# A change to a kernel

A Trainium2 kernel in raw Bass. Each change is traced through the code before it is run; then its result is given, and at the end why.

## The inputs

From the reference program:

~~~python
kernel_name = 'mk_flamingo_gated_d2_seqx_r8_3fe86b'
~~~

The reference program's inputs, by name, type and shape:

~~~text
x: float32 [16, 128, 256]
ctx_2048: float32 [16, 128, 256]
itok_BxS_0_1023: int32 [16, 128]
g_xattn: float32 [2]
g_ffn: float32 [2]
L0_xattn_ssm_kernel: float32 [16, 256]
L0_xattn_D: float32 [16]
L0_ffn_Wr: float32 [16, 256]
L0_ffn_bias: float32 [16]
L0_ffn_Wg: float32 [16, 256, 128]
L0_ffn_Wu: float32 [16, 256, 128]
L0_ffn_Wd: float32 [16, 128, 256]
L0_ffn_sWg: float32 [256, 128]
L0_ffn_sWu: float32 [256, 128]
L0_ffn_sWd: float32 [128, 256]
L1_xattn_W_kvc: float32 [256, 64]
L1_xattn_W_dq: float32 [256, 96]
L1_xattn_W_uq: float32 [96, 2048]
L1_xattn_W_qr: float32 [96, 1024]
L1_xattn_W_uk: float32 [64, 2048]
L1_xattn_W_kr: float32 [64, 64]
L1_xattn_W_uv: float32 [64, 2048]
L1_xattn_W_o: float32 [2048, 256]
L1_ffn_w1: float32 [682, 256]
L1_ffn_w3: float32 [682, 256]
L1_ffn_w2: float32 [256, 682]
~~~

## The kernel

This version passes the check below. Parts that the changes do not touch are left out, as marked.

~~~python
import concourse.bass as bass
from concourse import mybir
from contextlib import ExitStack
B, S, D = 16, 128, 256
NT = 16
DK = D // 128
E, I = 16, 128
NH0, HD0 = 16, 8
NB = 47
H, HD, KVC, QC, R = 16, 128, 64, 96, 64
HID = 682
NC = (HID + 127) // 128
LAST = HID - (NC - 1) * 128
NPAIR = HD0 * (HD0 + 1) // 2
PA = 21
PB = NPAIR - PA
LN_EPS = 1e-5
W_EPS = 1e-9
NEG = -1e30
LOOKBACK = 8
FFN_ROWS = (26, 27)
FFN_ABS = 8
FFN_SCALE = 11
TERNARY = (13, 14, 15, 20, 21, 22)
DVE_SUM = 256
EARLY = 10
GU_BANKS, Y_BANKS = (2, 5), (3, 4)
UP_BANKS = ((0, 1), (3, 4))
DOWN_BANKS = ((2, 5), (0, 1), (3, 4), (6, 7))
HALVES = 10
SUMS_DVE = (0, 1)
PARTNER = [(i + 16) % 32 for i in range(32)]
SCALE = 1.0 / (HD + R) ** 0.5
C_ID, C_COS, C_SIN, C_K4 = 0, 128, 256, 384
C_TRI, C_THR, C_IOTA, C_BLK, C_UP = 512, 768, 784, 800, 800 + NB
C_J = C_UP + 128
C_B = C_J + HD0
C_TOK = C_B + B
NCF = C_TOK + NT
def flamingo_kernel(nc, x, ctxd, segT, gates, ssm, ssmD, WrT, rbias, Wg, Wu, Wd, sWg, sWu, sWd,
                    Wkvc, Wdq, WuqT, Wqr, WukT, Wkr, WuvT, Wo, w1T, w3T, w2T, constf, out):
    f32, bf16, i32, u32 = mybir.dt.float32, mybir.dt.bfloat16, mybir.dt.int32, mybir.dt.uint32
    ALU = mybir.AluOpType
    ACT = mybir.ActivationFunctionType
    AX = mybir.AxisListType.X
    def diag(d):
        return (d * HD0 - d * (d - 1) // 2) * B
    ctx = ExitStack()
    with ctx:
        def sb(name, shape, dt=f32):
            return ctx.enter_context(nc.sbuf_tensor(name, shape, dt))
        def sem(name):
            return ctx.enter_context(nc.semaphore(name))
        cf = sb("cf", [128, NCF])
        cb = sb("cb", [128, 384], bf16)
        ident, cosT, sinT = cf[:, C_ID:C_ID + 128], cf[:, C_COS:C_COS + 128], cf[:, C_SIN:C_SIN + 128]
        identb, trib, placeb = cb[:, 0:128], cb[:, 128:256], cb[:, 256:384]
        onesb = sb("onesb", [128, 128], bf16)
        onesf = sb("onesf", [128, 128])
        X = sb("X", [128, NT, D])
        XN = sb("XN", [128, NT, D])
        CT = sb("CT", [128, DK, NT, 128])
        QT = sb("QT", [128, DK, NT, 128])
        WE = sb("WE", [128, (DK * E * 2 * I) + E * D])
        WGU = WE[:, 0:DK * E * 2 * I].rearrange("p (k e c) -> p k e c", k=DK, e=E)
        WD = WE[:, DK * E * 2 * I:].rearrange("p (e d) -> p e d", e=E)
# ... lines 67 to 70 left out
        gt = sb("gt", [128, 4])
        tg = sb("tg", [128, 4])
        WN = sb("WN", [QC, H // 2, 2, KVC])
        WRA, WRS = (WE[0:QC, lo:lo + 1024].rearrange("p (m a c) -> p m a c", m=H // 2, a=2) for lo in (9216, 10240))
        R2 = sb("R2", [128, 1536])
        CW = sb("CW", [128, H // 2, D])
# ... lines 77 to 90 left out
        small = sb("small", [128, 64])
# ... lines 92 to 99 left out
        AR = sb("AR", [128, 15872])
        def ar(lo, n):
            return AR[:, lo:lo + n]
        T = ar(0, 4096).rearrange("p (h l) -> p h l", h=NH0)
        kv = ar(8192, 2 * DK * NPAIR * B).rearrange("p (u k n) -> p u k n", u=2, k=DK)
# ... lines 105 to 110 left out
        RT = ar(6144, 2048)
        SG = 8192
# ... lines 113 to 134 left out
        Q = WE[:, 0:2048].rearrange("p (u h n) -> p u h n", u=2, h=2)
        P = WE[:, 2048:4096].rearrange("p (u i k) -> p u i k", u=2, i=8)
        PT = WE[:, 4096:6144].rearrange("p (u i k) -> p u i k", u=2, i=8)
# ... lines 138 to 141 left out
        OT = [v.rearrange("p (m b q) -> p m b q", m=H // 2, b=4) for v in (CTf, QTf)]
# ... lines 143 to 166 left out
        PSt = ctx.enter_context(nc.psum_tensor("PS", [128, 8, 512], f32))
        def bank(k, n=1):
            return PSt[:, k, :] if n == 1 else PSt[:, k:k + n, :]
        Xn = nc.dram_tensor("Xn", [NT * 128, D], f32, kind="Internal").ap()
        YG = nc.dram_tensor("YG", [NB * 128, D], f32, kind="Internal").ap()
        Z = nc.dram_tensor("Z", [NH0, 384], f32, kind="Internal").ap()
        Xm = nc.dram_tensor("Xm", [B, S, D], f32, kind="Internal").ap()
# ... lines 174 to 190 left out
        s.ident_in = sem("ident_in")
        s.zk_d = sem("zk_d")
        s.zk_out = sem("zk_out")
        s.const = sem("const")
# ... lines 195 to 214 left out
        s.small = sem("small")
        s.rstd1 = sem("rstd1")
        s.xn1 = sem("xn1")
        s.x_xp = sem("x_xp")
        s.x_T = sem("x_T")
        s.tg_ready = sem("tg_ready")
# ... lines 221 to 224 left out
        s.res1 = sem("res1")
# ... lines 226 to 265 left out
        s.kv_first = sem("kv_first")
# ... lines 267 to 270 left out
        s.prod_ready = sem("prod_ready")
# ... lines 272 to 308 left out
        s.ln1_stats = sem("ln1_stats")
# ... lines 310 to 322 left out
        ctx_in = [s.ctx0, s.ctx1, s.ctx2, s.ctx3]
        x_in = [s.x0, s.x1, s.x2, s.x3]
        yg_out = [s.yg0, s.yg1, s.yg2, s.yg3]
        def rope_sums(u, a):
            on_dve = u in SUMS_DVE
            earlier = [v for v in range(u) if (v in SUMS_DVE) == on_dve]
            count = sum(1 if v < HALVES else 2 for v in earlier)
            return (s.q_rd if on_dve else s.q_r), count + (1 if u < HALVES else a + 1)
        block = ctx.enter_context(nc.Block())
        @block.sync
        def _(sp):
            def rows_in(c):
                sp.dma_start(X[:, 4 * c:4 * c + 4, :], x[:, 4 * c:4 * c + 4, :]).then_inc(x_in[c], 16)
            def context_in(c):
                sp.dma_start(CT[:, :, 4 * c:4 * c + 4, :], ctxd[:, :, 4 * c:4 * c + 4, :]).then_inc(ctx_in[c], 16)
            def toeplitz_in(c):
                src = bass.AP(Z.tensor, 384 * 4 * c, [[1, 128], [384, 4], [1, 256]])
                sp.dma_start(T[:, 4 * c:4 * c + 4, :], src).then_inc(toep[c], 16)
# ... lines 341 to 343 left out
            rows_in(0)
            sp.dma_start(ident, constf[:, C_ID:C_ID + 128]).then_inc(s.ident_in, 16)
            sp.wait_ge(s.zk_d, 1)
            sp.dma_start(Z, zk[:, :]).then_inc(s.zk_out, 16)
# ... lines 348 to 354 left out
            context_in(2)
            sp.dma_start(cf[:, C_ID + 128:], constf[:, C_ID + 128:]).then_inc(s.const, 16)
            toeplitz_in(2)
            context_in(3)
# ... lines 359 to 375 left out
            for t in range(NT):
                if t < NT - 1:
                    sp.wait_ge(s.xn2, t + 1)
                else:
                    sp.wait_ge(s.xn2_last, 1)
                sp.dma_start(Xn[t * 128:(t + 1) * 128, :], XN[:, t, :]).then_inc(s.xn_out, 16)
            sp.wait_ge(s.out_ready, NT)
            for dst, src in ((uqT, WuqT), (ukT, WukT), (uvT, WuvT), (wo, Wo)):
                sp.dma_start(dst, src.rearrange("(h p) c -> p h c", p=128)).then_inc(s.ab_w, 16)
            for m in range(NB):
# ... lines 386 to 394 left out
                if m == 20:
                    sp.wait_ge(s.xm_out, 4 * HD0 * 16)
                if m >= 20 and m % 3 == 2 and (m - 20) // 3 < 8:
                    c = (m - 20) // 3
# ... lines 399 to 414 left out
        def _(act):
            act.dma_start(CT[:, :, 0:4, :], ctxd[:, :, 0:4, :]).then_inc(ctx_in[0], 16)
            act.dma_start(gt[:, :], gates.unsqueeze(0).to_broadcast([128, 4])).then_inc(s.small, 16)
            def normalise(t, signal):
                nc.scalar.activation(XN[:, t, :], X[:, t, :], ACT.Identity, bias=shift[:, t:t + 1],
                                     scale=rstd[:, t:t + 1]).then_inc(signal, 1)
            def squares(h):
                act.wait_ge(ctx_in[h // 4], 16)
                if h >= 2:
                    act.wait_ge(s.y_ready, h - 1)
                nc.scalar.activation(kv[:, h % 2, :, 0:HD0 * B], CT[:, :, h, :], ACT.Square).then_inc(s.kv_sq, 1)
            squares(0)
            squares(1)
            for c in range(5):
                if c < 4:
                    act.wait_ge(s.rstd1, 4 * c + 4)
                    for t in range(4 * c, 4 * c + 4):
                        normalise(t, s.xn1)
                if c >= 1:
                    for u in (2 * c - 2, 2 * c - 1):
                        act.wait_ge(s.x_xp, u + 1)
                        nc.scalar.activation(QT[:, :, 2 * u:2 * u + 2, :].rearrange("p k t n -> p t k n"),
                                             bank(6 + u % 2).rearrange("p (t k n) -> p t k n", t=2, k=DK), ACT.Copy).then_inc(s.x_T, 1)
                        if u == 1 or u == 4:
                            squares((2, 3)[u // 4])
            act.wait_ge(s.small, 16)
            nc.scalar.activation(tg[:, :], gt[:, :], ACT.Tanh).then_inc(s.tg_ready, 1)
            def shared_parts(g):
                act.wait_ge(s.sh_up, g + 1)
                nc.scalar.activation(shs[:, g, :], bank(UP_BANKS[g % 2][0]), ACT.Silu)
                if g >= 2:
                    act.wait_ge(s.sh_h, g - 1)
                nc.scalar.activation(shu[:, g % 2, :], bank(UP_BANKS[g % 2][1]), ACT.Copy).then_inc(s.sh_copied, 1)
            for t in range(NT):
                if t + 4 < NT:
                    squares(t + 4)
                if t < NT - 2:
                    act.wait_ge(s.rstd2, t + 1)
                    normalise(t, s.xn2)
                if t == NT - 3:
                    act.wait_ge(s.rstd2, t + 2)
                    normalise(t + 1, s.xn2)
                if 2 <= t < NT - 2:
                    act.wait_ge(s.res1, t + 3)
                    nc.scalar.activation(QT[:, :, t - 2, :], bank(6 + t % 2)[:, 256:512].rearrange("p (k n) -> p k n", k=DK),
                                         ACT.Copy).then_inc(s.xn2_T, 1)
            act.wait_ge(s.xn2_xp, 1)
            nc.scalar.activation(QT[:, :, 12:14, :], bank(5).rearrange("p (t k n) -> p k t n", t=2, k=DK), ACT.Copy).then_inc(s.xn2_T, 1)
            for i in range(2):
                act.wait_ge(s.xn2_xp, 2 + i)
                nc.scalar.activation(QT[:, :, 14 + i, :], bank(6 + i)[:, 0:256].rearrange("p (k n) -> p k n", k=DK), ACT.Copy).then_inc(s.xn2_T, 1)
            shared_parts(0)
            act.wait_ge(s.max_sub, 1)
            L = RT[:, 0:256]
# ... lines 469 to 472 left out
            for n in range(NB + 2):
                if n < NB:
# ... lines 475 to 477 left out
                    nc.scalar.activation(xgT[:, n % 2, :, :], bank(n % 2)[:, 0:256].rearrange("p (k t) -> p k t", k=DK),
                                         ACT.Copy).then_inc(s.xg_T, 1)
                m = n - 1
                if 0 <= m < NB:
# ... lines 482 to 486 left out
                if m >= 0:
                    act.wait_ge(s.y_blk, m + 1)
                    if m >= 4:
                        act.wait_ge(yg_out[m % 4], 16 * (m // 4))
                    nc.scalar.activation(yb[:, m % 4, :], bank(Y_BANKS[m % 2])[:, 0:D], ACT.Copy).then_inc(s.y_sb, 1)
            def latent(g, c):
                if c < 2:
                    act.wait_ge(s.xn3_xp, 2 * g + c + 1)
                    nc.scalar.activation(xbT[:, :, c * 256:(c + 1) * 256], bank(4 if g else 4 + c).rearrange("p (k n) -> p k n", k=DK),
                                         ACT.Copy).then_inc(s.xn3_T, 1)
                    if g == 0:
                        act.wait_ge(s.qc_ready if c else s.qc_first, 1)
                        nc.scalar.activation(qc[0][:, 256 * c:256 * c + 256], bank(2 + c)[0:QC, 0:256],
                                             ACT.Copy).then_inc(s.qc_sb if c else s.qc_left, 1)
                else:
                    act.wait_ge(s.qc_ready, g + 1)
                    nc.scalar.activation(qc[g % 2], bank(4)[0:QC, :], ACT.Copy).then_inc(s.qc_sb, 1)
            def q_nope(u):
                act.wait_ge(s.proj_n, u + 1)
                if u >= 2:
                    act.wait_ge(s.s_ready, 2 * u - 2)
                if u < HALVES:
                    nc.scalar.activation(Q[:, u % 2, 0, :], bank(2), ACT.Copy).then_inc(s.q_n, 1)
                    return
                nc.scalar.activation(Q[0:64, u % 2, 0, :], bank(2)[0:64, :], ACT.Copy)
                nc.scalar.activation(Q[64:128, u % 2, 1, :], bank(2)[64:128, :], ACT.Copy).then_inc(s.q_n, 1)
            act.wait_ge(s.ab_w, 8 * 16)
            nc.scalar.activation(Wkrs[:, :], Wkrs[:, :], ACT.Copy, scale=SCALE).then_inc(s.kr_w, 1)
            act.wait_ge(s.slots, 1)
            nc.scalar.activation(expsum[:, :], second[:, :], ACT.Exp)
            for c in range(4):
                act.wait_ge(s.kc_ready, c + 1)
                nc.scalar.activation(K01[0:64, :, 32 * c:32 * c + 32].rearrange("p b s -> p s b"),
                                     bank(c % 2)[0:64, :].rearrange("p (s b) -> p s b", b=B), ACT.Copy).then_inc(s.kc_sb, 1)
            for c in range(2):
                if c:
                    act.wait_ge(s.kr_ready, 2)
                    nc.scalar.activation(kr1, bank(1), ACT.Copy).then_inc(s.kr1_sb, 1)
                act.wait_ge(s.ab_ready, c + 1)
                nc.scalar.activation(WN[:, 4 * c:4 * c + 4, :, :], bank(4 + c)[0:QC, :].rearrange("p (m a c) -> p m a c", a=2, c=KVC),
                                     ACT.Copy, scale=SCALE).then_inc(s.ab_sb, 1)
            for c in range(4):
                act.wait_ge(s.cw_ready, c + 1)
                nc.scalar.activation(CW[:, 2 * c:2 * c + 2, :], bank(6 + c % 2).rearrange("p (m d) -> p m d", m=2),
                                     ACT.Copy).then_inc(s.cw_sb, 1)
            latent(0, 0)
            for c in range(2):
                act.wait_ge(s.kt_ready, c + 1)
                nc.scalar.activation(KVr[:, 8 * c:8 * c + 8, :], bank(6 + c).rearrange("p (b c) -> p b c", b=8), ACT.Copy).then_inc(s.kt_sb, 1)
            def split_rows(g, t):
                act.wait_ge(s.xn4_xp, 2 * g + t + 1)
                if g >= 2:
                    act.wait_ge(s.up_ready, NC * (g - 1))
                nc.scalar.activation(xp[g % 2][0][:, :, t * 256:(t + 1) * 256],
                                     bank(t if g else 4).rearrange("p (k n) -> p k n", k=DK), ACT.Copy).then_inc(s.split_hi, 1)
            latent(0, 1)
            q_nope(0)
            for u in range(34):
# ... lines 545 to 559 left out
                if 1 <= u < 33:
                    act.wait_ge(s.p_xp, u)
                    if u >= 3:
                        act.wait_ge(s.pv_ready, u - 2)
                    nc.scalar.activation(PT[:, (u - 1) % 2], bank(5, 2).rearrange("p a (i q) -> p (a i) q", i=4), ACT.Copy).then_inc(s.pt_sb, 1)
                if u >= 2:
                    act.wait_ge(s.pv_ready, u - 1)
                    if u - 2 >= 16:
                        act.wait_ge(s.op_ready, 8 * ((u - 2) // 8 - 1))
                    nc.scalar.activation(OT[(u - 2) // 8 % 2][:, (u - 2) % 8, :, :], bank(7).rearrange("p (b q) -> p b q", b=4),
                                         ACT.Copy).then_inc(s.ot_ready, 1)
                if g < 3 and m in (2, 4, 5):
                    latent(g + 1, (2, 4, 5).index(m))
                if u in FFN_ROWS:
                    split_rows(0, FFN_ROWS.index(u))
                if FFN_ABS <= u < FFN_ABS + 3:
                    i, w = u - FFN_ABS, (w1f, w3f, w2f)[u - FFN_ABS]
                    act.wait_ge(s.w_ffn, 64)
                    w = w.rearrange("p k n -> p (k n)")
                    nc.scalar.activation(wtmp[:, 0:w.shape[1]], w, ACT.Abs, accum_out=small[:, 32 + i:33 + i]).then_inc(s.abs_sum, 1)
                    act.wait_ge(s.abs_sum, i + 1)
            for n in range(4 * NC):
# ... lines 582 to 586 left out
                nc.scalar.activation(sl[0:m, n % 2, :], bank(2 + 2 * (n % 2))[0:m, :], ACT.Silu,
                                     scale=small[0:m, 40:41]).then_inc(s.up_silu, 1)
                act.wait_ge(s.g_ready, n + 1)
                if g >= 2 and c == 0:
                    act.wait_ge(s.dn_ready, 4 * (g - 1))
                nc.scalar.activation(gs[g % 2][0][0:m, c, :], gg[0:m, n % 2, :], ACT.Copy).then_inc(s.g_hi, 1)
                if c in (1, 2) and g < 3:
                    split_rows(g + 1, c - 1)
        @block.tensor
        def _(pe):
            mm = nc.tensor.matmul
            tr = nc.tensor.transpose
            pe.wait_ge(s.ident_in, 16)
            def transpose_rows(u):
                pe.wait_ge(s.xn1, 2 * u + 2)
                if u >= 2:
                    pe.wait_ge(s.x_T, u - 1)
                for t in range(2):
                    for k in range(DK):
                        ins = tr(bank(6 + u % 2)[:, (2 * t + k) * 128:(2 * t + k + 1) * 128],
                                 XN[:, 2 * u + t, k * 128:(k + 1) * 128], ident)
                ins.then_inc(s.x_xp, 1)
            def conv(h):
                if h == 0:
                    pe.wait_ge(s.kv_first, 1)
                else:
                    pe.wait_ge(s.kv_ready, h)
                pe.wait_ge(s.kv_sq, h + 1)
                if h % 4 == 0:
                    pe.wait_ge(toep[h // 4], 16)
                if h >= 2:
                    pe.wait_ge(s.prod_raw, h - 1)
                p = 3 * (h % 2)
                for lo, dst, n0, n in ((0, bank(p)[:, 0:PA * B], 0, PA * B), (0, bank(p + 2)[:, 0:PB * B], PA * B, PB * B),
                                       (1, bank(p + 1)[:, 0:PA * B], 0, PA * B),
                                       (1, bank(p + 2)[:, PB * B:2 * PB * B], PA * B, PB * B)):
                    for k in range(lo + 1):
                        ins = mm(dst, T[:, h, (lo - k) * 128:(lo - k + 1) * 128], kv[:, h % 2, k, n0:n0 + n],
                                 start=(k == 0), stop=(k == lo))
                ins.then_inc(s.y_ready, 1)
            def token_sum(t):
                pe.wait_ge(s.prod_ready, t + 1)
                if t == 0:
                    pe.wait_ge(s.x_T, NT // 2)
                if t >= 2:
                    pe.wait_ge(s.res1, t - 1)
                if t >= 6:
                    pe.wait_ge(s.xn2_T, t - 5)
                if t >= 4:
                    pe.wait_ge(s.xn2, t - 3)
                    for k in range(DK):
                        tr(bank(6 + t % 2)[:, 256 + k * 128:256 + (k + 1) * 128], XN[:, t - 4, k * 128:(k + 1) * 128], ident)
                for k, slots in enumerate(((0, 1, 2, 3), (0, 1, 2, 3, 6, 7))):
                    for i in slots:
                        ins = mm(bank(6 + t % 2)[:, k * 128:(k + 1) * 128], prod[:, t % 2, k, i * 128:(i + 1) * 128], ident,
                                 start=(i == 0), stop=(i == slots[-1]), is_transpose=True)
                ins.then_inc(s.out_ready, 1)
            def shared_up(g, c):
                if g >= 2:
                    pe.wait_ge(s.sh_copied, g - 1)
                for k in range(DK):
                    ins = mm(bank(UP_BANKS[g % 2][c]), sWgu[:, k, c, :], QT[:, k, 4 * g:4 * g + 4, :].rearrange("p t n -> p (t n)"),
                             start=(k == 0), stop=(k == DK - 1))
                if c:
                    ins.then_inc(s.sh_up, 1)
            def logits(lo, hi):
                for t in range(lo, hi):
                    for k in range(DK):
                        ins = mm(bank(2)[:, t * E:(t + 1) * E], QT[:, k, t, :], Wr[:, k, :], start=(k == 0), stop=(k == DK - 1))
                return ins
            for h in range(NT + 1):
                if h < NT:
                    conv(h)
                else:
                    pe.wait_ge(s.shared_w, 5 * 16)
                    pe.wait_ge(s.xn2_T, EARLY)
                    pe.wait_ge(s.prod_raw, NT - 1)
                    logits(0, EARLY).then_inc(s.lg_ready, 1)
                for u in ((0, 1, 2, 3), (4, 5, 6, 7))[h] if h < 2 else ():
                    transpose_rows(u)
                if h >= 1:
                    token_sum(h - 1)
            def shared_down(g):
                pe.wait_ge(s.sh_h, g + 1)
                for t in range(4):
                    ins = mm(bank(DOWN_BANKS[g][t // 2])[:, (t % 2) * 256:(t % 2 + 1) * 256], shs[:, g, t * 128:(t + 1) * 128], sWdn[:, :],
                             start=True, stop=True)
                ins.then_inc(s.sh_dn, 1)
            def turn_rows(t, b3, lo):
                for k in range(DK):
                    ins = tr(bank(b3)[:, lo + k * 128:lo + (k + 1) * 128], XN[:, t, k * 128:(k + 1) * 128], ident)
                return ins
# ... lines 679 to 682 left out
            pe.wait_ge(s.xn2, 15)
            pe.wait_ge(s.res1, NT - 1)
            turn_rows(14, 6, 0).then_inc(s.xn2_xp, 1)
            pe.wait_ge(s.xn2_T, 12)
            logits(EARLY, 12)
            shared_up(0, 0)
            pe.wait_ge(s.xn2_last, 1)
            pe.wait_ge(s.res1, NT)
            turn_rows(15, 7, 0).then_inc(s.xn2_xp, 1)
            pe.wait_ge(s.xn2_T, 14)
# ... lines 693 to 724 left out
            def spread():
                pe.wait_ge(s.spread, 1)
                pe.wait_ge(s.sh_res, 4)
                for v in range(4):
                    ins = mm(bank(6)[:, v * B:(v + 1) * B], SP4[:, v, :], cf[:, C_B:C_B + B], start=True, stop=True)
                ins.then_inc(s.spread_ps, 1)
# ... lines 731 to 733 left out
            for n in range(NB + 2):
# ... lines 735 to 759 left out
                if 0 <= m < NB:
# ... lines 761 to 763 left out
                    mm(bank(Y_BANKS[m % 2])[:, 0:D], hT[:, m % 2, :], WD[:, bass.ds(experts.pop(m), 1), :].rearrange("p e d -> p (e d)"),
                       start=True, stop=True).then_inc(s.y_blk, 1)
            spread()
            LATENT = (2, 4, 5)
            def latent(g, c):
# ... lines 769 to 772 left out
                if c < 2:
# ... lines 774 to 782 left out
                    if g == 0:
# ... lines 784 to 786 left out
                        for k in range(DK):
                            ins = mm(bank(2 + c)[0:QC, 0:256], Wdqs[:, k, :], xbT[:, k, c * 256:(c + 1) * 256],
                                     start=(k == 0), stop=(k == DK - 1))
                        ins.then_inc(s.qc_ready if c else s.qc_first, 1)
                else:
                    pe.wait_ge(s.xn3_T, 2 * g + 2)
# ... lines 793 to 795 left out
            def project(u):
                g, m = u // 8, u % 8
                if m == 0:
                    pe.wait_ge(s.qc_sb, g + 1)
                if u:
                    pe.wait_ge(s.q_n, u)
                    mm(bank(2), WN[:, m, :, :].rearrange("p a c -> p (a c)"), qc[g % 2], start=True, stop=True).then_inc(s.proj_n, 1)
                    pe.wait_ge(s.rope_read, u)
                mm(bank(3), (WRS if u < HALVES else WRA)[:, m, :, :].rearrange("p a c -> p (a c)"), qc[g % 2], start=True, stop=True).then_inc(s.proj, 1)
                if u == 0:
                    mm(bank(2), WN[:, m, :, :].rearrange("p a c -> p (a c)"), qc[g % 2], start=True, stop=True).then_inc(s.proj_n, 1)
# ... lines 807 to 838 left out
            def transpose_probs(u):
                pe.wait_ge(s.p_norm, u + 1)
                if u >= 1:
                    pe.wait_ge(s.pt_sb, u)
                for i in range(8):
                    ins = tr(bank(5 + i // 4)[:, (i % 4) * 128:(i % 4 + 1) * 128], P[:, u % 2, i, :], ident)
                ins.then_inc(s.p_xp, 1)
            def attend(u):
                g = u // 8
                pe.wait_ge(s.pt_sb, u + 1)
                if u >= 1:
                    pe.wait_ge(s.ot_ready, u)
                for b in range(4):
                    for a in range(2):
                        ins = mm(bank(7)[64 * a:64 * a + 64, b * 128:(b + 1) * 128], KVr[:, 4 * g + b, :], PT[:, u % 2, 4 * a + b, :],
                                 start=True, stop=True)
                ins.then_inc(s.pv_ready, 1)
            def out_piece(i, b3):
                g, b, half = i // 8, i % 8 // 2, i % 2
                pe.wait_ge(s.ot_ready, 8 * (g + 1))
                for m in range(H // 2):
                    ins = mm(bank(b3)[:, 0:128], OT[g % 2][:, m, b, :], CW[:, m, half * 128:(half + 1) * 128],
                             start=(m == 0), stop=(m == H // 2 - 1))
                ins.then_inc(s.op_ready, 1)
            def keys_rope(c):
                for half in range(2):
                    b = 8 * c + 4 * half
                    ins = mm(bank(c)[64 * half:64 * half + 64, :], Wkrs[:, :], K01[0:64, b:b + 4, :].rearrange("p b s -> p (b s)"),
                             start=True, stop=True)
                ins.then_inc(s.kr_ready, 1)
# ... lines 869 to 900 left out
            def keys_transposed():
                pe.wait_ge(s.cw_sb, 4)
                for c in range(2):
                    for i in range(8):
                        ins = tr(bank(6 + c)[:, i * 64:(i + 1) * 64], K01[0:64, 8 * c + i, :], ident[0:64, 0:64])
                    ins.then_inc(s.kt_ready, 1)
            def rows(g, t):
                pe.wait_ge(s.xn4, 4 * g + 2 * t + 2)
                if g >= 2:
                    pe.wait_ge(s.split_lo, 2 * (g - 1) + t + 1)
                for b in range(2):
                    for k in range(DK):
                        ins = tr(bank(t if g else 4)[:, k * 256 + b * 128:k * 256 + (b + 1) * 128], x3n[:, 2 * t + b, k * 128:(k + 1) * 128], ident)
                ins.then_inc(s.xn4_xp, 1)
# ... lines 915 to 932 left out
            def down(g, b):
                pe.wait_ge(s.g_lo, NC * (g + 1))
                if g == 0 and b < 2:
                    pe.wait_ge(s.res3, 31 + b)
                else:
                    pe.wait_ge(s.yout, 4 * g + b - 1)
                for c in range(NC):
                    m = min(128, HID - c * 128)
                    for q, part in enumerate(gs[g % 2]):
                        ins = mm(bank(6 + b % 2)[:, 0:D], part[0:m, c, b * 128:(b + 1) * 128], w2q[0:m, c, :],
                                 start=(c == 0 and q == 0), stop=(c == NC - 1 and q == 1))
                ins.then_inc(s.dn_ready, 1)
# ... lines 945 to 953 left out
            for u in range(34):
# ... lines 955 to 967 left out
                if u >= 10:
                    v = u - 1
                    if v // 8 < 3 and v % 8 in LATENT[0:2]:
                        pe.wait_ge(s.xn3_T, 2 * (v // 8 + 1) + LATENT.index(v % 8) + 1)
                    elif v // 8 < 3 and v % 8 == LATENT[2]:
                        pe.wait_ge(s.qc_sb, v // 8 + 2)
                    elif v == FFN_SCALE:
                        pe.wait_ge(s.scale_sb, 1)
                    elif v in FFN_ROWS:
                        pe.wait_ge(s.split_lo, FFN_ROWS.index(v) + 1)
                    elif v >= 10:
                        pe.wait_ge(s.res3, u - 10)
# ... lines 980 to 991 left out
                if u == FFN_SCALE:
                    pe.wait_ge(s.abs_sum, 3)
                    pe.wait_ge(s.res3, u - 9)
                    mm(bank(4)[:, 0:3], onesf[:, :], small[:, 32:35], start=True, stop=True).then_inc(s.scale_r, 1)
            for n in range(4 * NC):
                g, c = n // NC, n % NC
# ... lines 998 to 1026 left out
        def _(pool):
# ... lines 1028 to 1033 left out
            done = [0]
            def rsqrt(lo, n, wait, value, signal, shifted=False, added=False):
                pool.wait_ge(wait, value)
                if added:
                    tt(rstd[:, lo:lo + n], rstd[:, lo:lo + n], mhalf[:, lo:lo + n], ALU.pow).then_inc(signal, 1)
                    return
                nc.gpsimd.tensor_scalar(rstd[:, lo:lo + n], mv[:, lo:lo + n, 1], LN_EPS, None, ALU.add).then_inc(s.pool, 1)
                done[0] += 1
                pool.wait_ge(s.pool, done[0])
                ins = tt(rstd[:, lo:lo + n], rstd[:, lo:lo + n], mhalf[:, lo:lo + n], ALU.pow)
                if not shifted:
                    ins.then_inc(signal, 1)
                    return
                ins.then_inc(s.pool, 1)
                nc.gpsimd.tensor_scalar(shift[:, lo:lo + n], mv[:, lo:lo + n, 0], -1.0, None, ALU.mult).then_inc(s.pool, 1)
                done[0] += 2
                pool.wait_ge(s.pool, done[0])
                tt(shift[:, lo:lo + n], shift[:, lo:lo + n], rstd[:, lo:lo + n], ALU.mult).then_inc(signal, n)
            def products(h):
                pool.wait_ge(ctx_in[h // 4], 16)
                if h == 2:
                    pool.wait_ge(s.kv_first, 1)
                if h >= 2:
                    pool.wait_ge(s.y_ready, h - 1)
                for d in range(1, HD0):
                    n = (HD0 - d) * B
                    ins = tt(kv[:, h % 2, :, diag(d):diag(d) + n], CT[:, :, h, 0:n], CT[:, :, h, d * B:], ALU.mult)
                ins.then_inc(s.kv_ready, 1)
            rsqrt(0, 4, s.ln1_stats, 1, s.rstd1, True)
            products(1)
            for c in range(1, 4):
                rsqrt(4 * c, 4, s.ln1_stats, c + 1, s.rstd1, True)
            for h in range(NT):
                if h + 2 < NT:
                    products(h + 2)
                if h % 2 and h >= 3:
                    rsqrt(h - 3, 2, s.ln2_stats, h - 1, s.rstd2, True)
            rsqrt(NT - 2, 1, s.ln2_stats, NT - 1, s.rstd2, True)
            rsqrt(NT - 1, 1, s.ln2_stats, NT, s.rstd2)
            def shared_product(g):
                pool.wait_ge(s.sh_copied, g + 1)
                tt(shs[:, g, :], shs[:, g, :], shu[:, g % 2, :], ALU.mult).then_inc(s.sh_h, 1)
            def chained(ins):
                ins.then_inc(s.pool, 1)
                done[0] += 1
                pool.wait_ge(s.pool, done[0])
            shared_product(0)
            pool.wait_ge(s.exp_r, 1)
            pool.wait_ge(s.expsum, 1)
            pool.wait_ge(s.tg_ready, 1)
            chained(nc.gpsimd.tensor_scalar(expsum[:, :], expsum[:, :], W_EPS, 1.0, ALU.mult, ALU.add))
            chained(tt(expsum[:, :], expsum[:, :], second[:, :], ALU.add))
# ... lines 1086 to 1107 left out
            def gather(b):
                if b >= 4:
                    pool.wait_ge(s.res2, b - 3)
                for q in range(2):
                    pool.indirect_dma_start(out=gb[:, b % 4, q, :], out_offset=None, in_=YG,
                                            in_offset=bass.IndirectOffsetOnAxis(ap=slotB[:, q, b:b + 1], axis=0)).then_inc(gat[b % 4], 16)
# ... lines 1114 to 1153 left out
        def _(dve):
# ... lines 1155 to 1159 left out
            def link(ins):
                steps[0] += 1
                ins.then_inc(s.dve, 1)
                dve.wait_ge(s.dve, steps[0])
            def stats(t, wait_last, signal):
                link(nc.vector.bn_stats(st[:, t, :], X[:, t, :]))
                ins = nc.vector.bn_aggr(mv[:, t, :], st[:, t, :])
                if signal is not None:
                    ins.then_inc(signal, 1)
            def normalise(t, dst):
                return ts(dst, X[:, t, :], mv[:, t, 0:1], rstd[:, t:t + 1], ALU.subtract, ALU.mult)
            def both(first, step, n):
                (part, parts), (half, halves) = first.ap[0], first.ap[1]
                return bass.AP(first.tensor, first.offset, [[part, parts], [half, halves], [step, 2], [1, n]])
            nc.vector.memset(zk[:, :], 0.0).then_inc(s.zk_set, 1)
            dve.wait_ge(s.ssm, 32)
            tt(zk[:, 127:128], zk[:, 127:128], dsb[:, :], ALU.add).then_inc(s.zk_d, 1)
            for c in range(4):
                dve.wait_ge(x_in[c], 16)
                for t in range(4 * c, 4 * c + 4):
                    stats(t, None, s.ln1_stats if t == 4 * c + 3 else None)
                if c == 0:
                    dve.wait_ge(ctx_in[0], 16)
                    for d in range(1, HD0):
                        n = (HD0 - d) * B
                        ins = tt(kv[:, 0, :, diag(d):diag(d) + n], CT[:, :, 0, 0:n], CT[:, :, 0, d * B:], ALU.mult)
                    ins.then_inc(s.kv_first, 1)
            dve.wait_ge(s.ident_in, 16)
            dve.wait_ge(s.const, 16)
            link(nc.vector.tensor_copy(identb, ident))
            link(nc.vector.tensor_copy(trib, cf[:, C_UP:C_UP + 128]))
            link(nc.vector.tensor_copy(placeb, cf[:, C_K4:C_K4 + 128]))
            L = RT[:, 0:256].rearrange("p (t e) -> p t e", t=NT)
            top = R2[:, 0:128].rearrange("p (t v) -> p t v", t=NT)
            idx = R2[:, 128:256].bitcast(u32).rearrange("p (t v) -> p t v", t=NT)
            idf = R2[:, 256:288].rearrange("p (v t) -> p v t", v=2)
            oh = RT[:, 256:768].rearrange("p (v t e) -> p v t e", v=2, t=NT)
            def biased(lo, hi):
                return tt(L[:, lo:hi, :], bank(2)[:, lo * E:hi * E].rearrange("p (t e) -> p t e", e=E),
                          rb[:, :].unsqueeze(1).to_broadcast([128, hi - lo, E]), ALU.add)
            def largest(lo, hi):
                for t in range(lo, hi):
                    ins = nc.vector.max(top[:, t, :], L[:, t, :])
                return ins
            def indices(lo, hi):
                for t in range(lo, hi):
                    ins = nc.vector.max_index(idx[:, t, :], top[:, t, :], L[:, t, :])
                return ins
            def onehots(lo, hi):
                link(nc.vector.tensor_copy(idf[:, :, lo:hi].rearrange("p v t -> p t v"), idx[:, lo:hi, 0:2]))
                for v in range(2):
                    ins = tt(oh[:, v, lo:hi, :], idf[:, v, lo:hi].unsqueeze(2).to_broadcast([128, hi - lo, E]),
                             cf[:, C_IOTA:C_IOTA + E].unsqueeze(1).to_broadcast([128, hi - lo, E]), ALU.is_equal)
                return ins
            for h in range(NT + 1):
                if h < NT:
                    dve.wait_ge(s.y_ready, h + 1)
                    if h % 2 == 0:
                        dve.wait_ge(s.x_T, h // 2 + 1)
                    if h >= 2:
                        dve.wait_ge(s.out_ready, h - 1)
                    pr, q = prod[:, h % 2, :, :], QT[:, :, h, :]
                    p = 3 * (h % 2)
                    tt(pr[:, :, 0:HD0 * B], bank(p, 2)[:, :, 0:HD0 * B], q, ALU.mult)
                    for d in range(1, HD0):
                        n = (HD0 - d) * B
                        if d <= 2:
                            y = bank(p, 2)[:, :, diag(d):diag(d) + n]
                        else:
                            o = diag(d) - PA * B
                            y = bank(p + 2)[:, 0:2 * PB * B].rearrange("p (k n) -> p k n", k=2)[:, :, o:o + n]
                        ins = tt(both(pr[:, :, d * 144:d * 144 + n], 1024 - 272 * d, n),
                                 y.unsqueeze(2).to_broadcast([128, DK, 2, n]), both(q[:, :, 0:n], d * B, n), ALU.mult)
                    ins.then_inc(s.prod_raw, 1)
                t = h - 1
                if t == NT - 1:
                    dve.wait_ge(s.lg_ready, 1)
                    dve.wait_ge(s.shared_w, 5 * 16)
                    link(biased(0, EARLY))
                    link(largest(0, EARLY))
                if 0 <= t < NT:
                    if t == 0:
                        dve.wait_ge(s.tg_ready, 1)
                    dve.wait_ge(s.out_ready, t + 1)
                    stt(X[:, t, :], bank(6 + t % 2)[:, 0:256], tg[:, 0:1], X[:, t, :], ALU.mult, ALU.add).then_inc(s.res1, 1)
                if h < NT:
                    dve.wait_ge(s.prod_raw, h + 1)
# ... lines 1247 to 1249 left out
                if 0 <= t < NT:
                    dve.wait_ge(s.res1, t + 1)
                    stats(t, None, s.ln2_stats)
            indices(0, 6)
            dve.wait_ge(s.rstd2, NT)
            normalise(NT - 1, XN[:, NT - 1, :]).then_inc(s.xn2_last, 1)
            link(indices(6, EARLY))
            onehots(0, EARLY)
# ... lines 1258 to 1266 left out
            def ob(ap):
                return ap.unsqueeze(2).to_broadcast([128, 16, 16])
            def mb(ap):
                return ap.unsqueeze(1).to_broadcast([128, 16, 16])
# ... lines 1271 to 1307 left out
            def shared_residual(g):
                dve.wait_ge(s.sh_dn, g + 1)
                for c in range(2):
                    t = 4 * g + 2 * c
                    ins = stt(X[:, t:t + 2, :], bank(DOWN_BANKS[g][c]).rearrange("p (t d) -> p t d", t=2), tg[:, 2:3],
                              X[:, t:t + 2, :], ALU.mult, ALU.add)
                ins.then_inc(s.sh_res, 1)
# ... lines 1315 to 1323 left out
            def pick(n):
                e = dve.value_load(eid[0:1, n:n + 1], min_val=0, max_val=E - 1)
                if n >= 3:
                    dve.wait_ge(s.gu_ready, n - 2)
                nc.vector.tensor_copy(wgu[n % 3], WGU[:, :, bass.ds(e, 1), :].rearrange("p k e c -> p k (e c)")).then_inc(s.picked_w, 1)
# ... lines 1329 to 1334 left out
            def mask(c, step):
                d = R2[:, 0:512].rearrange("p (b k) -> p b k", b=4)
                if step == 0:
                    link(tt(d, cf[:, C_K4:C_K4 + 128].unsqueeze(1).to_broadcast([128, 4, 128]),
                            segf[:, 4 * c:4 * c + 4].unsqueeze(2).to_broadcast([128, 4, 128]), ALU.subtract))
                elif step == 1:
                    link(tt(d, d, d, ALU.mult))
                else:
                    ts(maskb[:, 4 * c:4 * c + 4, :], d, (LOOKBACK / 2.0) ** 2, NEG, ALU.is_gt, ALU.mult).then_inc(s.mask, 1)
                    dve.wait_ge(s.mask, c + 1)
# ... lines 1345 to 1370 left out
            def row(b):
                dve.wait_ge(s.rstd3, b + 1)
                if b >= 4:
                    dve.wait_ge(s.xn3_xp, 2 * (b // 4))
                normalise(b, xb[:, b % 4, :]).then_inc(s.xn3, 1)
# ... lines 1376 to 1388 left out
            def probs_scaled(u):
                dve.wait_ge(s.exp_done, 2 * u + 2)
                link(nc.vector.reciprocal(ri[:, u % 2, :], rs[:, u % 2, :]))
                tt(P[:, u % 2], P[:, u % 2], ri[:, u % 2, :].unsqueeze(2).to_broadcast([128, 8, 128]), ALU.mult).then_inc(s.p_norm, 1)
            def residual(i, b3):
                b, half = 4 * (i // 8) + i % 8 // 2, i % 2
                dve.wait_ge(s.op_ready, i + 1)
                x_ = X[:, b, half * 128:(half + 1) * 128]
                stt(x_, bank(b3)[:, 0:128], tg[:, 1:2], x_, ALU.mult, ALU.add).then_inc(s.res3, 1)
                if half:
                    dve.wait_ge(s.res3, i + 1)
                    stats(b, None, s.d_stats if b % 4 == 3 else None)
            sc = small[:, 40:43]
            def scales():
                dve.wait_ge(s.scale_r, 1)
                ts(sc, bank(4)[:, 0:3], 1.0 / (HID * D), None, ALU.mult).then_inc(s.scale_sb, 1)
                dve.wait_ge(s.scale_sb, 1)
            def thresholds():
                link(ts(small[:, 43:46], sc, 0.5, None, ALU.mult))
                link(ts(small[:, 46:49], sc, -0.5, None, ALU.mult))
                link(nc.vector.reciprocal(small[:, 50:51], sc[:, 0:1]))
                link(ts(small[:, 50:51], small[:, 50:51], 0.5, None, ALU.mult))
                link(tt(small[:, 49:50], sc[:, 0:1], sc[:, 1:2], ALU.mult))
                link(tt(small[:, 49:50], small[:, 49:50], sc[:, 2:3], ALU.mult))
                link(ts(small[:, 49:50], small[:, 49:50], tg[:, 3:4], 2.0, ALU.mult, ALU.mult))
            def ternary(i, half):
                w, q, n = ((w1f, w1q, DK * HID), (w3f, w3q, DK * HID), (w2f, w2q, NC * D))[i]
                w, q = w.rearrange("p k n -> p (k n)"), q.rearrange("p k n -> p (k n)")
                low = wtmp[:, 0:n]
                if not half:
                    link(ts(low, w, small[:, 46 + i:47 + i], None, ALU.is_lt))
                    return
                stt(q, w, small[:, 43 + i:44 + i], low, ALU.is_gt, ALU.subtract).then_inc(s.ternary, 1)
                dve.wait_ge(s.ternary, i + 1)
# ... lines 1423 to 1436 left out
            def keys_add(c, half):
                b, k = 8 * c + 4 * half, 64 * half
                for lo, dst in ((64, K01), (0, K10)):
                    ins = tt(dst[lo:lo + 64, b:b + 4, :].rearrange("p b s -> p (b s)"), turned[0][k:k + 64, :],
                             turned[1][k:k + 64, :], ALU.add)
                ins.then_inc(s.kr_sb, 1)
            def rows(g):
                dve.wait_ge(s.rstd4, g + 1)
                if g >= 1:
                    dve.wait_ge(s.xn4_xp, 2 * g)
                for b in range(4):
                    normalise(4 * g + b, x3n[:, b, :]).then_inc(s.xn4, 1)
            def split_rows(g, t):
                h = slice(t * 256, (t + 1) * 256)
                dve.wait_ge(s.split_hi, 2 * g + t + 1)
                tt(xp[g % 2][1][:, :, h], bank(t if g else 4).rearrange("p (k n) -> p k n", k=DK), xp[g % 2][0][:, :, h],
                   ALU.subtract).then_inc(s.split_lo, 1)
            def output(g, b, b3):
                dve.wait_ge(s.dn_ready, 4 * g + b + 1)
                stt(X[:, 4 * g + b, :], bank(b3)[:, 0:D], small[:, 49:50], X[:, 4 * g + b, :], ALU.mult, ALU.add).then_inc(s.yout, 1)
# ... lines 1457 to 1536 left out
_OUT = (B, S, D)
def _rotation_order():
    import numpy as np
    r = np.arange(R)
    return r % 16 + 16 * (r // 32) + R // 2 * (r % 32 // 16)
# ... lines 1542 to 1544 left out
    cf = np.zeros((128, NCF), np.float32)
# ... lines 1546 to 1561 left out
def kernel(x, ctx_2048, itok_BxS_0_1023, g_xattn, g_ffn, L0_xattn_ssm_kernel, L0_xattn_D, L0_ffn_Wr, L0_ffn_bias,
# ... lines 1563 to 1569 left out
    def t(a):
        return np.ascontiguousarray(np.asarray(a).T)
    def tiles(a):
        return np.ascontiguousarray(np.asarray(a).reshape(B, NH0, HD0, D).transpose(2, 0, 1, 3)).reshape(128, NT, D)
    def back(a, axis):
        a = np.asarray(a)
        halves = a.reshape(a.shape[:axis] + (DK, 128) + a.shape[axis + 1:])
        return np.ascontiguousarray(np.flip(halves, axis + 1)).reshape(a.shape)
    cf = _constants()
# ... lines 1579 to 1588 left out
    for name, a in given.items():
        a = np.ascontiguousarray(a)
        arrays[f"in_{name}"] = a
        args.append(nc.dram_tensor(f"in_{name}", a.shape, mybir.dt.from_np(a.dtype), kind="ExternalInput").ap())
    args.append(nc.dram_tensor("out_0", _OUT, mybir.dt.float32, kind="ExternalOutput").ap())
# ... lines 1594 to 1597 left out
~~~

## The check

Each version is built for the chip and then run in the instruction-level simulator with its race detector on. The run must end, and the outputs must be finite and agree with the reference within bounds. A version can fail by a data race, a semaphore race, a deadlock, NaN or inf, wrong values, a read of memory that it has not written, or a refusal by the build. The simulator fills memory that was never written with NaN and refuses most reads of bytes that still belong to an earlier tile.

## Change 1, to the kernel above

~~~diff
--- before.py
+++ after.py
@@ -24,6 +24,7 @@
 TERNARY = (13, 14, 15, 20, 21, 22)
 DVE_SUM = 256
 EARLY = 10
+ROW_STEPS = (0, 1, 3, 4)
 GU_BANKS, Y_BANKS = (2, 5), (3, 4)
 UP_BANKS = ((0, 1), (3, 4))
 DOWN_BANKS = ((2, 5), (0, 1), (3, 4), (6, 7))
@@ -425,20 +426,21 @@
                 nc.scalar.activation(kv[:, h % 2, :, 0:HD0 * B], CT[:, :, h, :], ACT.Square).then_inc(s.kv_sq, 1)
             squares(0)
             squares(1)
-            for c in range(5):
-                if c < 4:
-                    act.wait_ge(s.rstd1, 4 * c + 4)
-                    for t in range(4 * c, 4 * c + 4):
-                        normalise(t, s.xn1)
-                if c >= 1:
-                    for u in (2 * c - 2, 2 * c - 1):
-                        act.wait_ge(s.x_xp, u + 1)
-                        nc.scalar.activation(QT[:, :, 2 * u:2 * u + 2, :].rearrange("p k t n -> p t k n"),
-                                             bank(6 + u % 2).rearrange("p (t k n) -> p t k n", t=2, k=DK), ACT.Copy).then_inc(s.x_T, 1)
-                        if u == 1 or u == 4:
-                            squares((2, 3)[u // 4])
-            act.wait_ge(s.small, 16)
-            nc.scalar.activation(tg[:, :], gt[:, :], ACT.Tanh).then_inc(s.tg_ready, 1)
+            for c in range(4):
+                act.wait_ge(s.rstd1, 4 * c + 4)
+                for t in range(4 * c, 4 * c + 4):
+                    normalise(t, s.xn1)
+                if c == 2:
+                    squares(4)
+                for t in range(4 * c, 4 * c + 4):
+                    act.wait_ge(s.x_xp, t + 1)
+                    nc.scalar.activation(QT[:, :, t, :], bank(6 + t % 2)[:, 256:512].rearrange("p (k n) -> p k n", k=DK),
+                                         ACT.Copy).then_inc(s.x_T, 1)
+                if c == 0:
+                    act.wait_ge(s.small, 16)
+                    nc.scalar.activation(tg[:, :], gt[:, :], ACT.Tanh).then_inc(s.tg_ready, 1)
+                if c < 2:
+                    squares(2 + c)
             def shared_parts(g):
                 act.wait_ge(s.sh_up, g + 1)
                 nc.scalar.activation(shs[:, g, :], bank(UP_BANKS[g % 2][0]), ACT.Silu)
@@ -446,8 +448,8 @@
                     act.wait_ge(s.sh_h, g - 1)
                 nc.scalar.activation(shu[:, g % 2, :], bank(UP_BANKS[g % 2][1]), ACT.Copy).then_inc(s.sh_copied, 1)
             for t in range(NT):
-                if t + 4 < NT:
-                    squares(t + 4)
+                if t + 5 < NT:
+                    squares(t + 5)
                 if t < NT - 2:
                     act.wait_ge(s.rstd2, t + 1)
                     normalise(t, s.xn2)
@@ -597,14 +599,12 @@
             mm = nc.tensor.matmul
             tr = nc.tensor.transpose
             pe.wait_ge(s.ident_in, 16)
-            def transpose_rows(u):
-                pe.wait_ge(s.xn1, 2 * u + 2)
-                if u >= 2:
-                    pe.wait_ge(s.x_T, u - 1)
-                for t in range(2):
-                    for k in range(DK):
-                        ins = tr(bank(6 + u % 2)[:, (2 * t + k) * 128:(2 * t + k + 1) * 128],
-                                 XN[:, 2 * u + t, k * 128:(k + 1) * 128], ident)
+            def transpose_row(t):
+                pe.wait_ge(s.xn1, t + 1)
+                if t >= 2:
+                    pe.wait_ge(s.x_T, t - 1)
+                for k in range(DK):
+                    ins = tr(bank(6 + t % 2)[:, 256 + k * 128:256 + (k + 1) * 128], XN[:, t, k * 128:(k + 1) * 128], ident)
                 ins.then_inc(s.x_xp, 1)
             def conv(h):
                 if h == 0:
@@ -626,8 +626,8 @@
                 ins.then_inc(s.y_ready, 1)
             def token_sum(t):
                 pe.wait_ge(s.prod_ready, t + 1)
-                if t == 0:
-                    pe.wait_ge(s.x_T, NT // 2)
+                if t == 4:
+                    pe.wait_ge(s.x_T, NT)
                 if t >= 2:
                     pe.wait_ge(s.res1, t - 1)
                 if t >= 6:
@@ -662,8 +662,10 @@
                     pe.wait_ge(s.xn2_T, EARLY)
                     pe.wait_ge(s.prod_raw, NT - 1)
                     logits(0, EARLY).then_inc(s.lg_ready, 1)
-                for u in ((0, 1, 2, 3), (4, 5, 6, 7))[h] if h < 2 else ():
-                    transpose_rows(u)
+                if h in ROW_STEPS:
+                    c = ROW_STEPS.index(h)
+                    for t in range(4 * c, 4 * c + 4):
+                        transpose_row(t)
                 if h >= 1:
                     token_sum(h - 1)
             def shared_down(g):
@@ -1059,12 +1061,12 @@
                     n = (HD0 - d) * B
                     ins = tt(kv[:, h % 2, :, diag(d):diag(d) + n], CT[:, :, h, 0:n], CT[:, :, h, d * B:], ALU.mult)
                 ins.then_inc(s.kv_ready, 1)
-            rsqrt(0, 4, s.ln1_stats, 1, s.rstd1, True)
-            products(1)
-            for c in range(1, 4):
+            for c in range(4):
                 rsqrt(4 * c, 4, s.ln1_stats, c + 1, s.rstd1, True)
+                if c < 3:
+                    products(c + 1)
             for h in range(NT):
-                if h + 2 < NT:
+                if 3 < h + 2 < NT:
                     products(h + 2)
                 if h % 2 and h >= 3:
                     rsqrt(h - 3, 2, s.ln2_stats, h - 1, s.rstd2, True)
@@ -1174,21 +1176,17 @@
             nc.vector.memset(zk[:, :], 0.0).then_inc(s.zk_set, 1)
             dve.wait_ge(s.ssm, 32)
             tt(zk[:, 127:128], zk[:, 127:128], dsb[:, :], ALU.add).then_inc(s.zk_d, 1)
-            for c in range(4):
+            def row_stats(c):
                 dve.wait_ge(x_in[c], 16)
                 for t in range(4 * c, 4 * c + 4):
                     stats(t, None, s.ln1_stats if t == 4 * c + 3 else None)
-                if c == 0:
-                    dve.wait_ge(ctx_in[0], 16)
-                    for d in range(1, HD0):
-                        n = (HD0 - d) * B
-                        ins = tt(kv[:, 0, :, diag(d):diag(d) + n], CT[:, :, 0, 0:n], CT[:, :, 0, d * B:], ALU.mult)
-                    ins.then_inc(s.kv_first, 1)
-            dve.wait_ge(s.ident_in, 16)
-            dve.wait_ge(s.const, 16)
-            link(nc.vector.tensor_copy(identb, ident))
-            link(nc.vector.tensor_copy(trib, cf[:, C_UP:C_UP + 128]))
-            link(nc.vector.tensor_copy(placeb, cf[:, C_K4:C_K4 + 128]))
+            dve.wait_ge(ctx_in[0], 16)
+            for d in range(1, HD0):
+                n = (HD0 - d) * B
+                ins = tt(kv[:, 0, :, diag(d):diag(d) + n], CT[:, :, 0, 0:n], CT[:, :, 0, d * B:], ALU.mult)
+            ins.then_inc(s.kv_first, 1)
+            row_stats(0)
+            row_stats(1)
             L = RT[:, 0:256].rearrange("p (t e) -> p t e", t=NT)
             top = R2[:, 0:128].rearrange("p (t v) -> p t v", t=NT)
             idx = R2[:, 128:256].bitcast(u32).rearrange("p (t v) -> p t v", t=NT)
@@ -1214,8 +1212,7 @@
             for h in range(NT + 1):
                 if h < NT:
                     dve.wait_ge(s.y_ready, h + 1)
-                    if h % 2 == 0:
-                        dve.wait_ge(s.x_T, h // 2 + 1)
+                    dve.wait_ge(s.x_T, h + 1)
                     if h >= 2:
                         dve.wait_ge(s.out_ready, h - 1)
                     pr, q = prod[:, h % 2, :, :], QT[:, :, h, :]
@@ -1231,6 +1228,14 @@
                         ins = tt(both(pr[:, :, d * 144:d * 144 + n], 1024 - 272 * d, n),
                                  y.unsqueeze(2).to_broadcast([128, DK, 2, n]), both(q[:, :, 0:n], d * B, n), ALU.mult)
                     ins.then_inc(s.prod_raw, 1)
+                if h < 2:
+                    row_stats(2 + h)
+                if h == 4:
+                    dve.wait_ge(s.ident_in, 16)
+                    dve.wait_ge(s.const, 16)
+                    link(nc.vector.tensor_copy(identb, ident))
+                    link(nc.vector.tensor_copy(trib, cf[:, C_UP:C_UP + 128]))
+                    link(nc.vector.tensor_copy(placeb, cf[:, C_K4:C_K4 + 128]))
                 t = h - 1
                 if t == NT - 1:
                     dve.wait_ge(s.lg_ready, 1)
~~~

### Trace

1. The hunks in order.
 - `ROW_STEPS = (0, 1, 3, 4)` is new.
 - ACT: row pairs filling banks 6/7 become single rows. Each row is copied from `bank(6 + t % 2)[:, 256:512]` to `QT[:, :, t, :]`, with `x_T` once per row. `tg` moves to c == 0, `squares(2)`, `(3)`, `(4)` move, and the later loop does `squares(t + 5)`.
 - PE: `transpose_row(t)` writes columns 256:512 of bank 6 + t%2, with `x_xp` per row. In `token_sum`, the `x_T` wait moves from t == 0 (value 8 pairs) to t == 4 (value 16 rows). Rows go out at h = 0, 1, 3, 4.
 - Pool: `rsqrt` and `products` interleave.
 - DVE: the first products lead, `row_stats(0..1)` come before the loop and `(2)`, `(3)` inside h = 0, 1. The wait becomes `x_T, h + 1`. The `identb` copies move to h == 4.

2. Does the new startup order stall?
 - conv(0) needs `kv_first`, `kv_sq` 1 and `toep[0]`; none depends on LN.
 - Rows 0..3 need `xn1` 1..4, from `rstd1` 4, from `ln1_stats` 1, which DVE gives before its loop.
 - ACT frees rows one by one (`x_T`). DVE h = 0 gets `y_ready` 1 and `x_T` 1, then does `row_stats(2)`.
 - Pool does rsqrt(0), products(1), rsqrt(4), products(2) (`y_ready` 1), rsqrt(8) (`ln1_stats` 3), products(3) (`y_ready` 2), rsqrt(12).
 - ACT at c = 2 runs `squares(4)`, needing `y_ready` 3, i.e. conv(2). That needs `kv_ready` 2, `kv_sq` 3 and `prod_raw` 1, with token_sum(0) before it on PE. All are reachable without rows 8..11, which PE issues only at h = 3. No cycle here.

3. A middle trip: PE conv(5) needs `kv_sq` 6.
 - `squares(5)` is ACT's first act at t = 0, needing `y_ready` 4.
 - token_sum(4) needs `xn2` 1, from `rstd2` 1, which pool gives at h = 3 after products(5) (`y_ready` 4) and `ln2_stats` 2.
 - In general conv(t+5) needs ACT trip t, which follows trip t-1's wait `res1` t+2, i.e. token t+1, already summed at PE iteration t+2.
 - At the end `squares(15)` comes at t = 10. The counts close: 16 squares, 15 `kv_ready`, 16 `x_T`, 16 `x_xp`.

4. Are values overwritten early?
 - `squares(4)` rewrites `kv[:, 0]` after `y_ready` 3, which is conv(2)'s last matmul.
 - products(3) has `y_ready` 2, so conv(1) has read slot 1.
 - `normalise(0, s.xn2)` rewrites XN row 0 after ACT itself passed `x_xp` 16.
 - `rstd`, `mv` and `shift` rows 0, 1 are rewritten through the chain `xn1`, `x_xp`, `x_T`, DVE, `ln2_stats`.
 - `tg` is still guarded by `tg_ready` at t == 0. The `identb` group is still guarded by `ident_in` and `const`; printed readers of `cb` before DVE h = 4 are none.

5. Do row data and sums share bytes in PSUM?
 - Rows use columns 256:512, sums use 0:256 of the same bank.
 - token_sum(4) is the first to put XN rows into 256:512, and `if t == 4: pe.wait_ge(s.x_T, NT)` closes that.
 - The sum's `start` flags clear written-bits across the bank, but finished rows are not accumulated into and their data stays. Byte overlap is closed.

6. Does sharing the bank itself stay ordered? The Trainium skill's PSUM page says two engines touching one bank and quadrant at the same time collide even at disjoint columns, reads against reads included. So each engine pair on banks 6 and 7 needs an order.
 - PE h = 1 runs conv(1), rows 4, 5, 6, 7, then token_sum(0). Row 6 is in bank 6, columns 256:512; row 7 waits `x_T` 6, so only rows 0..5 are known to be copied.
 - token_sum(0) waits `prod_ready` 1, which rests on DVE's h = 0 work (`y_ready` 1, `x_T` 1). Its t >= 2, t == 4 and t >= 6 waits do not apply.
 - It writes bank 6, columns 0:256. ACT's copy of row 6, signalled by `x_T` 7, is ordered by nothing against that write. The removed line `pe.wait_ge(s.x_T, NT // 2)` used to cover this.
 - By the same count token_sum(1) on bank 7 has no wait on `x_T` 8, the copy of row 7.

7. Is DVE's side ordered?
 - Row 8 (bank 6) follows token_sum(1), which waited `prod_ready` 2. DVE issues the work after `prod_raw` 2 behind the bank 6 read of token 0 (its incrementing lines are left out), so that pair appears closed.
 - Row 9 (bank 7) at h = 3 waits `xn1` 10 and `x_T` 8. conv(3) before it waits `kv_ready` 3, `kv_sq` 4 and `prod_raw` 2.
 - DVE reads token 1 from `bank(7)[:, 0:256]` in its h = 2 trip, signalled by `res1` 2, after `prod_raw` 3. None of the PE waits reaches that far. `res1` is waited on only in token_sum, which comes after the rows.
 - PE's write of row 9 and DVE's read of bank 7 are therefore unordered. Row 12 in bank 6 meets DVE's read of token 2 the same way at h = 4.

8. ACT against DVE: ACT copies row 10 from bank 6 waiting only on `x_xp`. For the xn2 rows, `act.wait_ge(s.res1, t + 3)` puts ACT's copy behind DVE's read of the same bank. For x rows nothing similar remains.

9. Could timing keep them apart? Row 7 is released by the copy of row 5, and ACT then copies row 6. PE has two transposes before token_sum(0) if `prod_ready` 1 has already come. The accesses can lie close together, but no wait makes them overlap or stay apart. An order-based detector at bank grain would report it on any schedule; one comparing bytes only would not.

10. Weighing: semaphore counts, kv slots, XN reuse and byte ranges in PSUM close. The remaining fault is the sharing of banks 6 and 7: token_sum(0) against ACT's copy of row 6 comes first, then row 9 against DVE's read of token 1. The likeliest forecast is a PSUM bank conflict, with a pass possible if only overlapping bytes are judged.

Verdict before the run: it fails with a data race (chance of passing: 36 in 100).

### Result

The version failed with a data race.

~~~text
PsumBankConflict: PSUM bank conflict (core 0): PE WRITE(PS) and the earlier Activation READ(PS) both use PSUM bank 6, partitions 0-31, and nothing orders them: the earlier instruction is Activation instruction #21 and engine PE is only synchronized with Activation instructions through #20.
Prior Instruction I-341 : ACT Activation wait:S[x_xp]>=7 out=[dt.float32@QT_set+768:[[4096, 128], [2048, 2], [1, 128]]] in=[dt.float32@PS_set+3328:[[4096, 128], [1, 256]], 0, 1, 0] func=ActivationFunctionType.Copy  update:S[x_T]++1
Current Instruction I-1797 :  PE Matmult wait:S[prod_ready]>=1 out=[dt.float32@PS_set+3072:[[4096, 128], [1, 128]]] in=[dt.float32@cf_set:[[1015, 128], [1, 128]], dt.float32@AR_set+10496:[[15872, 128], [1, 128]]] start_tensor_calc=True stop_tensor_calc=False is_transpose=True tile_size=(128, 128) tile_position=(0, 0) 
~~~

## Trying a fix

Step 6 found it: I-1797 is `token_sum(0)` writing bank 6; I-341, Activation #21, is the copy of row 6 after `x_xp` 7. PE knows Activation only through #20. Each early sum needs `x_T` for its bank; steps 7 and 8 need `res1` before later rows.

~~~diff
--- before.py
+++ after.py
@@ -604,4 +604,6 @@
                 if t >= 2:
                     pe.wait_ge(s.x_T, t - 1)
+                if t >= 8:
+                    pe.wait_ge(s.res1, t // 4)
                 for k in range(DK):
                     ins = tr(bank(6 + t % 2)[:, 256 + k * 128:256 + (k + 1) * 128], XN[:, t, k * 128:(k + 1) * 128], ident)
@@ -627,6 +629,6 @@
             def token_sum(t):
                 pe.wait_ge(s.prod_ready, t + 1)
-                if t == 4:
-                    pe.wait_ge(s.x_T, NT)
+                if t < 4:
+                    pe.wait_ge(s.x_T, (7, 8, 11, NT)[t])
                 if t >= 2:
                     pe.wait_ge(s.res1, t - 1)
~~~

Sums 0 to 3 now follow the copies of rows 6, 7, 10 and 15; the last also covers sum 4. Rows 8 to 11 wait for `res1` 2 and rows 12 to 15 for `res1` 3, so ACT's copies inherit that order through `x_xp`. Both counts come from sums PE issued one step earlier, so no cycle appears. A left-out reader of `cb` or another hidden fault remains a modest risk. Chance of passing: 86 in 100.

The patched version passed the check.

The run confirms that the two hunks together pass the check; neither was tested alone, and the patched version was not run on a chip. It cures the fault, since the missing orders are supplied as waits. For row 8 it asks slightly too much: bank 6 needs `res1` 1, while `t // 4` gives 2, so that row's transposes can no longer overlap DVE's read of token 1 in bank 7. The single-row startup order stays.

## Why change 1 failed

The deciding rule is in the message and on the Trainium skill's PSUM page: two engines on one bank and quadrant need an order even at disjoint columns. In the passing kernel `if t == 0: pe.wait_ge(s.x_T, NT // 2)` held the first sum, and so every later one, behind all eight pair copies. By that page a chip is harmed when the two accesses overlap in time: an error and mostly wrong read data (not run).

The trace in hindsight. The forecast was right, and step 6 decided it. One false statement, in step 7: "`res1` is waited on only in token_sum". PE also has `pe.wait_ge(s.res1, NT - 1)` and `pe.wait_ge(s.res1, NT)` before `turn_rows`; both come later, so the finding there stands. Step 7's closing of row 8 rests on left-out `prod_ready` lines. Its second fault, row 9 against DVE's read of token 1 and row 12 against token 2, is likely real, but no run reported it; the patched version waits for `res1` 2 and 3 there. The result settles step 9's doubt: disjoint columns are reported. Unnamed in the trace: row 10's copy against `token_sum(2)`, and row 15's against `token_sum(3)`.

To carry over. When a change lets two uses share a PSUM bank, or moves or drops a wait between them, check for each pair of accesses by different engines to one bank and quadrant that a chain of waits still orders them, because disjoint columns of one bank and quadrant still conflict.
